# A change to a kernel

A Trainium2 kernel in Tile for eight cores. Each change is traced through the code before it is run; then its result is given, and at the end why.

## The inputs

From the reference program:

~~~python
kernel_name = 'mk_seq_preln_d1_jaxref_r8_7d34bc'
_drawn_inputs = setup_float32
def setup_float32(seed: int=0):
    np.random.seed(seed)
    _w = jnp.asarray
    def _L0_attn_setup():
        import jax, jax.numpy as jnp
        import numpy as np
        key = jax.random.key(0)
        k1, k2, k3 = jax.random.split(key, 3)
        N, S, D = (8, 256, 128)
        x = jax.random.normal(k1, (N, S, D), dtype=jnp.float32)
        std = np.sqrt(2.0 / D).astype(np.float32)
        w_lhs = jax.random.normal(k2, (1, 1, D), dtype=jnp.float32) * std
        w_rhs = jax.random.normal(k3, (1, 1, D), dtype=jnp.float32) * std
        return {'x': x, 'w_lhs': w_lhs, 'w_rhs': w_rhs}
    _L0_attn_in = _L0_attn_setup()
    def _L0_ffn_setup():
        import math
        import jax, jax.numpy as jnp
        import numpy as np
        TOP_K = 2
        _GELU_C = math.sqrt(2.0 / math.pi)
        def gelu_new(x):
            return 0.5 * x * (1.0 + jnp.tanh(_GELU_C * (x + 0.044715 * x * x * x)))
        key = jax.random.key(0)
        ks = jax.random.split(key, 6)
        B, T, C, E, H = (2, 256, 128, 8, 512)
        s_in = 1.0 / math.sqrt(C)
        s_hid = 1.0 / math.sqrt(H)
        return {'x': jax.random.normal(ks[0], (B, T, C), dtype=jnp.float32), 'router_w': jax.random.normal(ks[1], (E, C), dtype=jnp.float32) * s_in, 'w_fc': jax.random.normal(ks[2], (E, C, H), dtype=jnp.float32) * s_in, 'b_fc': jax.random.normal(ks[3], (E, H), dtype=jnp.float32) * 0.02, 'w_proj': jax.random.normal(ks[4], (E, H, C), dtype=jnp.float32) * s_hid, 'b_proj': jax.random.normal(ks[5], (E, C), dtype=jnp.float32) * 0.02}
    _L0_ffn_in = _L0_ffn_setup()
    _d = {'L0_attn_x': _L0_attn_in['x'], 'L0_attn_w_lhs': _L0_attn_in['w_lhs'], 'L0_attn_w_rhs': _L0_attn_in['w_rhs'], 'L0_ffn_router_w': _L0_ffn_in['router_w'], 'L0_ffn_w_fc': _L0_ffn_in['w_fc'], 'L0_ffn_b_fc': _L0_ffn_in['b_fc'], 'L0_ffn_w_proj': _L0_ffn_in['w_proj'], 'L0_ffn_b_proj': _L0_ffn_in['b_proj']}
    _x0 = _d['L0_attn_x']
    _d['L0_attn_x'] = jax.random.normal(jax.random.fold_in(jax.random.key(0), 1), (4, 1024, 128), dtype=_x0.dtype)
    del _x0
    return _d
def setup_float32(seed=0):
    import zlib
    import numpy as np
    out = dict(_drawn_inputs(seed))
    spreads = {}
    factors = {'L0_ffn_b_fc': 6.116, 'L0_ffn_b_proj': 4.093}
    for name, (base, spread) in spreads.items():
        noise = np.random.default_rng([zlib.crc32(name.encode()), seed]).standard_normal(out[name].shape)
        drawn = base * np.exp(spread * noise) if base else spread * noise
        out[name] = jnp.asarray(drawn.astype(out[name].dtype))
    for name, factor in factors.items():
        out[name] = (out[name] * factor).astype(out[name].dtype)
    return out
def setup_inputs():
    return {k: jnp.asarray(v).astype(jnp.bfloat16) for k, v in setup_float32(0).items()}
~~~

## The kernel

This version passes the check below.

~~~python
import concourse.bass as bass
from concourse import mybir
from concourse.masks import make_identity
F32 = mybir.dt.float32
BF = mybir.dt.bfloat16
ACT = mybir.ActivationFunctionType
ALU = mybir.AluOpType
ET = mybir.EngineType
PSUM = bass.MemoryType.PSUM
def input_shard_spec():
    return {"L0_attn_x": (("core_a", "core_b"), None, None)}
def kernel(tc, ins, outs):
    nc = tc.nc
    x = ins["L0_attn_x"]
    wl, wr = ins["L0_attn_w_lhs"], ins["L0_attn_w_rhs"]
    rw = ins["L0_ffn_router_w"]
    wfc, bfc = ins["L0_ffn_w_fc"], ins["L0_ffn_b_fc"]
    wpj, bpj = ins["L0_ffn_w_proj"], ins["L0_ffn_b_proj"]
    out = outs[0]
    with tc.tile_pool(name="sb", bufs=1) as sb, tc.tile_pool(name="wk", bufs=3) as wk, \
         tc.tile_pool(name="psA", bufs=2, space=PSUM) as psA, \
         tc.tile_pool(name="psB", bufs=2, space=PSUM) as psB, \
         tc.tile_pool(name="psC", bufs=2, space=PSUM) as psC, \
         tc.manual_schedule(engines={ET.PE, ET.Activation, ET.DVE, ET.SP}):
        S = lambda shape, dt, name: sb.tile(shape, dt, name=name)
        xs = S([128, 8, 128], BF, "xs")
        xh = x.rearrange("n (h p j) d -> p (n h) (j d)", h=2, p=128)
        nc.sync.dma_start(out=xs[:, 0:4, :], in_=xh[:, 0:1, :])
        nc.scalar.dma_start(out=xs[:, 4:8, :], in_=xh[:, 1:2, :])
        wlr = S([128, 2], BF, "wlr")
        nc.scalar.dma_start(out=wlr[:, 0:1], in_=wl.rearrange("a b d -> d (a b)"))
        nc.scalar.dma_start(out=wlr[:, 1:2], in_=wr.rearrange("a b d -> d (a b)"))
        w1r = S([128, 8, 512], BF, "w1r")
        w1b = S([128, 8, 512], BF, "w1b")
        w1 = S([128, 8, 512], BF, "w1")
        w2 = S([128, 8, 4, 128], BF, "w2")
        wfcv = wfc.rearrange("e c h -> c e h")
        for q in range(2):
            es = slice(4 * q, 4 * q + 4)
            nc.sync.dma_start(out=w1r[:, es, :], in_=wfcv[:, es, :])
            nc.sync.dma_start(out=w1b[:, es, :], in_=wfcv[0:1, es, :].broadcast_to([128, 4, 512]))
        nc.sync.dma_start(out=w2[:], in_=wpj.rearrange("e (p j) c -> p e j c", j=4))
        rws = S([8, 128], BF, "rws")
        nc.gpsimd.dma_start(out=rws[:], in_=rw[:, :])
        bps = S([8, 128], BF, "bps")
        nc.gpsimd.dma_start(out=bps[:], in_=bpj[:, :])
        nc.scalar.preload_act_table_set("natural_log_exp_and_others")
        pid = nc.vector.partition_id()
        own = nc.vector.snap((pid % 2) * 4)
        ident = S([128, 128], BF, "ident")
        make_identity(nc, ident[:])
        identf = S([128, 128], F32, "identf")
        make_identity(nc, identf[:])
        mhalf = S([128, 8], F32, "mhalf")
        nc.gpsimd.memset(mhalf[:], -0.5)
        iot = S([128, 8], F32, "iot")
        nc.gpsimd.iota(iot[:], pattern=[[1, 8]], base=0, channel_multiplier=0, allow_small_or_imprecise_dtypes=True)
        xn = S([128, 8, 130], BF, "xn")
        nc.gpsimd.memset(xn[:, :, 128:130], 1.0)
        eps = S([128, 1], F32, "eps")
        nc.gpsimd.memset(eps[:], 1e-5)
        wcol = S([128, 1], F32, "wcol")
        st = S([128, 8, 6], F32, "st")
        mv = S([128, 8, 2], F32, "mv")
        rstd = S([128, 8], F32, "rstd")
        xo = S([128, 4, 128], BF, "xo")
        kT = S([128, 8, 128], BF, "kT")
        qT = S([128, 512], BF, "qT")
        def src(k):
            off = own + k if k < 4 else (4 - own) + (k - 4)
            return xs[:, bass.ds(off, 1), :].rearrange("p a d -> p (a d)")
        def rstd_act(r, v):
            nc.scalar.activation(r, v, ACT.Ln, bias=eps[:, 0:1])
            nc.scalar.activation(r, r, ACT.Exp, scale=-0.5)
        def stats(lo, hi):
            for k in range(lo, hi):
                nc.vector.bn_stats(st[:, k, :], src(k))
            for k in range(lo, hi):
                nc.vector.bn_aggr(mv[:, k, :], st[:, k, :])
        def norm(k):
            nc.vector.tensor_scalar(xn[:, k, 0:128], src(k), mv[:, k, 0:1], rstd[:, k:k + 1],
                                    op0=ALU.subtract, op1=ALU.mult)
        stats(0, 4)
        rstd_act(rstd[:, 0:4], mv[:, 0:4, 1])
        stats(4, 8)
        rstd_act(rstd[:, 4:8], mv[:, 4:8, 1])
        nc.vector.tensor_tensor(wcol[:], wlr[:, 0:1], wlr[:, 1:2], op=ALU.mult)
        pt0 = psC.tile([128, 4, 128], BF, name="pt0", tag="c")
        for k in range(4):
            norm(k)
            nc.tensor.transpose(pt0[:, k, :], xn[:, k, 0:128], ident[:])
        nc.scalar.activation(qT[:], pt0.rearrange("p a b -> p (a b)"), ACT.Copy, scale=wcol[:, 0:1])
        nc.vector.tensor_copy(kT[:, 0:4, :], pt0[:])
        pt1 = psC.tile([128, 4, 128], BF, name="pt1", tag="c")
        for k in range(4, 8):
            norm(k)
            nc.tensor.transpose(pt1[:, k - 4, :], xn[:, k, 0:128], ident[:])
        nc.vector.tensor_copy(kT[:, 4:8, :], pt1[:])
        ex = [S([128, 8, 256], BF, f"ex{h}") for h in range(2)]
        av = [psB.tile([128, 2, 256], F32, name=f"av{h}", tag="b") for h in range(2)]
        def scores(h, g):
            sc = psA.tile([128, 4, 256], F32, name="sc", tag="a")
            for i in range(4):
                nc.tensor.matmul(sc[:, i, :], lhsT=kT[:, 4 * g + i, :], rhs=qT[:, h * 256:(h + 1) * 256],
                                 start=True, stop=True)
            nc.scalar.activation(ex[h][:, 4 * g:4 * g + 4, :], sc[:], ACT.Exp)
        def avmm(h, g):
            for t in range(4 * g, 4 * g + 4):
                for s in range(2):
                    nc.tensor.matmul(av[h][:, s, 0:129], lhsT=ex[h][:, t, s * 128:(s + 1) * 128],
                                     rhs=xn[:, t, 0:129], start=(t == 0 and s == 0), stop=(t == 7),
                                     skip_group_check=True)
        x1 = S([128, 4, 128], F32, "x1")
        rl = S([128, 4], F32, "rl")
        st2 = S([128, 4, 6], F32, "st2")
        mv2 = S([128, 4, 2], F32, "mv2")
        rs2 = S([128, 4], F32, "rs2")
        xn2 = S([128, 4, 128], BF, "xn2")
        hT = [S([128, 2, 128], BF, f"hT{h}") for h in range(2)]
        x1T = S([128, 4, 128], F32, "x1T")
        def resid(h):
            hs = slice(2 * h, 2 * h + 2)
            nc.vector.reciprocal(rl[:, hs], av[h][:, :, 128])
            for s in range(2 * h, 2 * h + 2):
                nc.vector.scalar_tensor_tensor(x1[:, s, :], in0=av[h][:, s % 2, 0:128], scalar=rl[:, s:s + 1],
                                               in1=src(s), op0=ALU.mult, op1=ALU.add)
            for s in range(2 * h, 2 * h + 2):
                nc.vector.bn_stats(st2[:, s, :], x1[:, s, :])
            for s in range(2 * h, 2 * h + 2):
                nc.vector.bn_aggr(mv2[:, s, :], st2[:, s, :])
        def rstd2(h):
            hs = slice(2 * h, 2 * h + 2)
            if h == 0:
                rstd_act(rs2[:, hs], mv2[:, hs, 1])
            else:
                nc.gpsimd.tensor_scalar(rs2[:, hs], mv2[:, hs, 1], 1e-5, None, op0=ALU.add)
                nc.gpsimd.tensor_tensor(rs2[:, hs], rs2[:, hs], mhalf[:, hs], op=ALU.pow)
        def ln2(h):
            for s in range(2 * h, 2 * h + 2):
                nc.vector.tensor_scalar(xn2[:, s, :], x1[:, s, :], mv2[:, s, 0:1], rs2[:, s:s + 1],
                                        op0=ALU.subtract, op1=ALU.mult)
            nc.vector.memset(xn2[:, 2 * h:2 * h + 2, 0:1], 1.0)
        def ln2T(h):
            pt = psC.tile([128, 2, 128], BF, name="pt2", tag="c")
            for i in range(2):
                nc.tensor.transpose(pt[:, i, :], xn2[:, 2 * h + i, :], ident[:])
            nc.vector.tensor_copy(hT[h][:], pt[:])
        rwT = S([128, 8], F32, "rwT")
        rwc = S([8, 128], F32, "rwc")
        rwm = S([8, 1], F32, "rwm")
        def router_prep():
            nc.vector.tensor_reduce(rwm[:], rws[:], axis=mybir.AxisListType.X, op=ALU.add)
            nc.vector.tensor_scalar(rwm[:], rwm[:], 1.0 / 128, None, op0=ALU.mult)
            nc.vector.tensor_scalar(rwc[:], rws[:], rwm[:, 0:1], None, op0=ALU.subtract)
            prw = psC.tile([128, 8], F32, name="prw", tag="c")
            nc.tensor.transpose(prw[:], rwc[:], identf[0:8, 0:8])
            nc.vector.tensor_copy(rwT[:], prw[:])
        top = S([128, 4, 8], F32, "top")
        tix = S([128, 4, 8], mybir.dt.uint32, "tix")
        tif = S([128, 4, 2], F32, "tif")
        dl = S([128, 4, 1], F32, "dl")
        th = S([128, 4, 1], F32, "th")
        pw = S([128, 4, 2], F32, "pw")
        r1 = S([128, 4, 8], F32, "r1")
        r2 = S([128, 4, 8], F32, "r2")
        cmb = S([128, 4, 8], F32, "cmb")
        cmbb = S([128, 4, 8], BF, "cmbb")
        acc = S([128, 4, 128], F32, "acc")
        cT = S([8, 4, 128], BF, "cT")
        lg = S([128, 4, 8], F32, "lg")
        def router_a(h):
            hs = slice(2 * h, 2 * h + 2)
            pf = psC.tile([128, 2, 128], F32, name="pf", tag="c")
            for i in range(2):
                nc.tensor.transpose(pf[:, i, :], x1[:, 2 * h + i, :], identf[:])
            nc.vector.tensor_copy(x1T[:, hs, :], pf[:])
            plg = psC.tile([128, 2, 8], F32, name="plg", tag="c")
            for i in range(2):
                nc.tensor.matmul(plg[:, i, :], lhsT=x1T[:, 2 * h + i, :], rhs=rwT[:], start=True, stop=True)
            nc.vector.tensor_copy(lg[:, hs, :], plg[:])
            for s in range(2 * h, 2 * h + 2):
                nc.vector.max(top[:, s, :], lg[:, s, :])
            nc.vector.tensor_tensor(dl[:, hs, 0], top[:, hs, 0], top[:, hs, 1], op=ALU.subtract)
            nc.vector.tensor_tensor(dl[:, hs, 0], dl[:, hs, 0], rs2[:, hs], op=ALU.mult)
            nc.scalar.activation(th[:, hs, :], dl[:, hs, :], ACT.Tanh, scale=0.5)
            for s in range(2 * h, 2 * h + 2):
                nc.vector.max_index(tix[:, s, :], top[:, s, :], lg[:, s, :])
            nc.vector.tensor_copy(tif[:, hs, :], tix[:, hs, 0:2])
            nc.vector.tensor_scalar(pw[:, hs, 0:1], th[:, hs, :], 0.5, 0.5, op0=ALU.mult, op1=ALU.add)
            nc.vector.tensor_scalar(pw[:, hs, 1:2], th[:, hs, :], -0.5, 0.5, op0=ALU.mult, op1=ALU.add)
            for s in range(2 * h, 2 * h + 2):
                nc.vector.tensor_scalar(r1[:, s, :], iot[:], tif[:, s, 0:1], pw[:, s, 0:1],
                                        op0=ALU.is_equal, op1=ALU.mult)
                nc.vector.tensor_scalar(r2[:, s, :], iot[:], tif[:, s, 1:2], pw[:, s, 1:2],
                                        op0=ALU.is_equal, op1=ALU.mult)
            nc.vector.tensor_tensor(cmb[:, hs, :], r1[:, hs, :], r2[:, hs, :], op=ALU.add)
            nc.vector.tensor_copy(cmbb[:, hs, :], cmb[:, hs, :])
        def router_b(h):
            hs = slice(2 * h, 2 * h + 2)
            pct = psC.tile([8, 2, 128], BF, name="pct", tag="c")
            for i in range(2):
                nc.tensor.transpose(pct[:, i, :], cmbb[:, 2 * h + i, :], ident[:])
            nc.vector.tensor_copy(cT[:, hs, :], pct[:])
            pbp = psC.tile([128, 2, 128], F32, name="pbp", tag="c")
            for i in range(2):
                nc.tensor.matmul(pbp[:, i, :], lhsT=cT[:, 2 * h + i, :], rhs=bps[:], start=True, stop=True)
            nc.vector.tensor_tensor(acc[:, hs, :], pbp[:], x1[:, hs, :], op=ALU.add)
        scores(0, 0)
        scores(0, 1)
        for q in range(2):
            es = slice(4 * q, 4 * q + 4)
            nc.vector.tensor_tensor(w1[:, es, :], w1r[:, es, :], w1b[:, es, :], op=ALU.subtract)
            nc.sync.dma_start(out=w1[0:1, es, :], in_=bfc[es, :].rearrange("(a e) h -> a e h", a=1))
        router_prep()
        avmm(0, 0)
        scores(1, 0)
        avmm(0, 1)
        scores(1, 1)
        resid(0)
        rstd2(0)
        nc.scalar.preload_act_table(ACT.Gelu_apprx_tanh)
        ln2(0)
        avmm(1, 0)
        avmm(1, 1)
        ln2T(0)
        resid(1)
        rstd2(1)
        mine = [S([128, 2, 128], BF, f"mine{h}") for h in range(2)]
        hb = {}
        def ffn1(h, e):
            p1 = psA.tile([128, 4, 256], F32, name="p1", tag="a")
            for j in range(4):
                nc.tensor.matmul(p1[:, j, :], lhsT=w1[:, e, j:512:4], rhs=hT[h].rearrange("p a b -> p (a b)"),
                                 start=True, stop=True)
            hh = wk.tile([128, 4, 256], BF, name="hh")
            hb[h, e] = hh
            nc.scalar.activation(hh[:], p1[:], ACT.Gelu_apprx_tanh)
        def ffn2(h, e):
            hh = hb.pop((h, e))
            p2 = psB.tile([128, 2, 128], F32, name="p2", tag="b")
            for s in range(2):
                for j in range(4):
                    nc.tensor.matmul(p2[:, s, :], lhsT=hh[:, j, s * 128:(s + 1) * 128], rhs=w2[:, e, j, :],
                                     start=(j == 0), stop=(j == 3))
            for i in range(2):
                s = 2 * h + i
                dst = mine[h][:, i, :] if e == 7 else acc[:, s, :]
                nc.vector.scalar_tensor_tensor(dst, in0=p2[:, i, :], scalar=cmb[:, s, e:e + 1],
                                               in1=acc[:, s, :], op0=ALU.mult, op1=ALU.add)
        every = [S([128, 8, 256], BF, f"every{h}") for h in range(2)]
        outv = out.rearrange("n (h p j) d -> p (n h) (j d)", h=2, p=128)
        with tc.collective(replica_groups=[list(range(8))], shared_outs=[e[:] for e in every], sems=2) as cc:
            def send(h):
                cc.remote_dma_broadcast_einops(every[h][:], mine[h].rearrange("p a b -> p (a b)"),
                                               remote_sem=cc.sems[h], repeat="R p f -> S p R f")
            def recv(h):
                cc.wait_inc(cc.sems[h], 16, acquire=[every[h][:]])
                nc.sync.dma_start(out=outv[:, :, 256 * h:256 * h + 256], in_=every[h][:])
            steps = [(h, e) for h in range(2) for e in range(8)]
            ffn1(*steps[0])
            router_a(0)
            ffn1(*steps[1])
            router_b(0)
            for i, (h, e) in enumerate(steps):
                if i + 2 < len(steps):
                    if i == 1:
                        ln2(1)
                        ln2T(1)
                        router_a(1)
                    if i == 3:
                        router_b(1)
                    ffn2(h, e)
                    ffn1(*steps[i + 2])
                else:
                    ffn2(h, e)
                if (h, e) == (0, 7):
                    send(0)
                    recv(0)
            send(1)
            recv(1)
~~~

## The check

Each version is built for the chip and then run in the instruction-level simulator with its race detector on. The run must end, and the outputs must be finite and agree with the reference within bounds. A version can fail by a data race, a semaphore race, a deadlock, NaN or inf, wrong values, a read of memory that it has not written, or a refusal by the build. The simulator fills memory that was never written with NaN and refuses most reads of bytes that still belong to an earlier tile. Tile gives a tile its slot at its first write; tiles of one tag take their slots in the order in which the code first writes them, while other ready work may be reordered; a deadlock over slots is found when the kernel is built. The race detector takes semaphore waits and drains, with what follows from them, as order. Queue order serves between TensorE's matmuls and transposes, except in the row-tile case below; on another engine it does not order a compute instruction's write after an earlier compute instruction's read, whatever the distance. It also counts as data races, when nothing orders them, two engines on one PSUM bank and 32-partition quadrant, reads included; two matmuls from different row tiles of one tiling mode into one bank and quadrant; and two Pool instructions in which different Q7 cores both read or both write the same 16 partitions, the cores being counted from each operand's start partition. A wait on an engine's compute instruction covers its earlier compute instructions. Most reads of SBUF or PSUM bytes last written under another tensor's name are refused, padding included.

## Change 1, to the kernel above

~~~diff
--- before.py
+++ after.py
@@ -28,7 +28,7 @@
         nc.sync.dma_start(out=xs[:, 0:4, :], in_=xh[:, 0:1, :])
         nc.scalar.dma_start(out=xs[:, 4:8, :], in_=xh[:, 1:2, :])
         wlr = S([128, 2], BF, "wlr")
-        nc.scalar.dma_start(out=wlr[:, 0:1], in_=wl.rearrange("a b d -> d (a b)"))
+        nc.sync.dma_start(out=wlr[:, 0:1], in_=wl.rearrange("a b d -> d (a b)"))
         nc.scalar.dma_start(out=wlr[:, 1:2], in_=wr.rearrange("a b d -> d (a b)"))
         w1r = S([128, 8, 512], BF, "w1r")
         w1b = S([128, 8, 512], BF, "w1b")
@@ -45,8 +45,9 @@
         bps = S([8, 128], BF, "bps")
         nc.gpsimd.dma_start(out=bps[:], in_=bpj[:, :])
         nc.scalar.preload_act_table_set("natural_log_exp_and_others")
-        pid = nc.vector.partition_id()
-        own = nc.vector.snap((pid % 2) * 4)
+        own = {}
+        for eng in (nc.vector, nc.scalar):
+            own[eng] = eng.snap((eng.partition_id() % 2) * 4)
         ident = S([128, 128], BF, "ident")
         make_identity(nc, ident[:])
         identf = S([128, 128], F32, "identf")
@@ -66,8 +67,8 @@
         xo = S([128, 4, 128], BF, "xo")
         kT = S([128, 8, 128], BF, "kT")
         qT = S([128, 512], BF, "qT")
-        def src(k):
-            off = own + k if k < 4 else (4 - own) + (k - 4)
+        def src(k, eng=nc.vector):
+            off = own[eng] + k if k < 4 else (4 - own[eng]) + (k - 4)
             return xs[:, bass.ds(off, 1), :].rearrange("p a d -> p (a d)")
         def rstd_act(r, v):
             nc.scalar.activation(r, v, ACT.Ln, bias=eps[:, 0:1])
@@ -84,18 +85,26 @@
         rstd_act(rstd[:, 0:4], mv[:, 0:4, 1])
         stats(4, 8)
         rstd_act(rstd[:, 4:8], mv[:, 4:8, 1])
-        nc.vector.tensor_tensor(wcol[:], wlr[:, 0:1], wlr[:, 1:2], op=ALU.mult)
         pt0 = psC.tile([128, 4, 128], BF, name="pt0", tag="c")
         for k in range(4):
             norm(k)
             nc.tensor.transpose(pt0[:, k, :], xn[:, k, 0:128], ident[:])
-        nc.scalar.activation(qT[:], pt0.rearrange("p a b -> p (a b)"), ACT.Copy, scale=wcol[:, 0:1])
         nc.vector.tensor_copy(kT[:, 0:4, :], pt0[:])
-        pt1 = psC.tile([128, 4, 128], BF, name="pt1", tag="c")
-        for k in range(4, 8):
+        nc.vector.tensor_tensor(wcol[:], wlr[:, 0:1], wlr[:, 1:2], op=ALU.mult)
+        nc.vector.tensor_scalar(qT[:], kT[:, 0:4, :].rearrange("p a b -> p (a b)"), wcol[:, 0:1], None, op0=ALU.mult)
+        nmr = S([128, 4], F32, "nmr")
+        nc.vector.scalar_tensor_tensor(nmr[:], in0=mv[:, 4:8, 0], scalar=-1.0, in1=rstd[:, 4:8],
+                                       op0=ALU.mult, op1=ALU.mult)
+        for k in (6, 7):
+            nc.scalar.activation(xn[:, k, 0:128], src(k, nc.scalar), ACT.Identity, scale=rstd[:, k:k + 1],
+                                 bias=nmr[:, k - 4:k - 3])
+        for k in (4, 5):
             norm(k)
-            nc.tensor.transpose(pt1[:, k - 4, :], xn[:, k, 0:128], ident[:])
-        nc.vector.tensor_copy(kT[:, 4:8, :], pt1[:])
+        def other_T():
+            pt1 = psC.tile([128, 4, 128], BF, name="pt1", tag="c")
+            for k in range(4, 8):
+                nc.tensor.transpose(pt1[:, k - 4, :], xn[:, k, 0:128], ident[:])
+            nc.vector.tensor_copy(kT[:, 4:8, :], pt1[:])
         ex = [S([128, 8, 256], BF, f"ex{h}") for h in range(2)]
         av = [psB.tile([128, 2, 256], F32, name=f"av{h}", tag="b") for h in range(2)]
         def scores(h, g):
@@ -116,6 +125,7 @@
         mv2 = S([128, 4, 2], F32, "mv2")
         rs2 = S([128, 4], F32, "rs2")
         xn2 = S([128, 4, 128], BF, "xn2")
+        nc.gpsimd.memset(xn2[:, :, 0:1], 1.0)
         hT = [S([128, 2, 128], BF, f"hT{h}") for h in range(2)]
         x1T = S([128, 4, 128], F32, "x1T")
         def resid(h):
@@ -137,9 +147,8 @@
                 nc.gpsimd.tensor_tensor(rs2[:, hs], rs2[:, hs], mhalf[:, hs], op=ALU.pow)
         def ln2(h):
             for s in range(2 * h, 2 * h + 2):
-                nc.vector.tensor_scalar(xn2[:, s, :], x1[:, s, :], mv2[:, s, 0:1], rs2[:, s:s + 1],
+                nc.vector.tensor_scalar(xn2[:, s, 1:128], x1[:, s, 1:128], mv2[:, s, 0:1], rs2[:, s:s + 1],
                                         op0=ALU.subtract, op1=ALU.mult)
-            nc.vector.memset(xn2[:, 2 * h:2 * h + 2, 0:1], 1.0)
         def ln2T(h):
             pt = psC.tile([128, 2, 128], BF, name="pt2", tag="c")
             for i in range(2):
@@ -168,15 +177,19 @@
         acc = S([128, 4, 128], F32, "acc")
         cT = S([8, 4, 128], BF, "cT")
         lg = S([128, 4, 8], F32, "lg")
-        def router_a(h):
+        def x1_T(h):
             hs = slice(2 * h, 2 * h + 2)
             pf = psC.tile([128, 2, 128], F32, name="pf", tag="c")
             for i in range(2):
                 nc.tensor.transpose(pf[:, i, :], x1[:, 2 * h + i, :], identf[:])
             nc.vector.tensor_copy(x1T[:, hs, :], pf[:])
+        def logits(h):
             plg = psC.tile([128, 2, 8], F32, name="plg", tag="c")
             for i in range(2):
                 nc.tensor.matmul(plg[:, i, :], lhsT=x1T[:, 2 * h + i, :], rhs=rwT[:], start=True, stop=True)
+            return plg
+        def router_a(h, plg):
+            hs = slice(2 * h, 2 * h + 2)
             nc.vector.tensor_copy(lg[:, hs, :], plg[:])
             for s in range(2 * h, 2 * h + 2):
                 nc.vector.max(top[:, s, :], lg[:, s, :])
@@ -185,16 +198,16 @@
             nc.scalar.activation(th[:, hs, :], dl[:, hs, :], ACT.Tanh, scale=0.5)
             for s in range(2 * h, 2 * h + 2):
                 nc.vector.max_index(tix[:, s, :], top[:, s, :], lg[:, s, :])
-            nc.vector.tensor_copy(tif[:, hs, :], tix[:, hs, 0:2])
-            nc.vector.tensor_scalar(pw[:, hs, 0:1], th[:, hs, :], 0.5, 0.5, op0=ALU.mult, op1=ALU.add)
-            nc.vector.tensor_scalar(pw[:, hs, 1:2], th[:, hs, :], -0.5, 0.5, op0=ALU.mult, op1=ALU.add)
-            for s in range(2 * h, 2 * h + 2):
-                nc.vector.tensor_scalar(r1[:, s, :], iot[:], tif[:, s, 0:1], pw[:, s, 0:1],
-                                        op0=ALU.is_equal, op1=ALU.mult)
-                nc.vector.tensor_scalar(r2[:, s, :], iot[:], tif[:, s, 1:2], pw[:, s, 1:2],
-                                        op0=ALU.is_equal, op1=ALU.mult)
-            nc.vector.tensor_tensor(cmb[:, hs, :], r1[:, hs, :], r2[:, hs, :], op=ALU.add)
-            nc.vector.tensor_copy(cmbb[:, hs, :], cmb[:, hs, :])
+            g = nc.gpsimd
+            g.tensor_copy(tif[:, hs, :], tix[:, hs, 0:2])
+            for q, r in ((0, r1), (1, r2)):
+                g.tensor_tensor(r[:, hs, :], iot[:].rearrange("p (a e) -> p a e", a=1).broadcast_to([128, 2, 8]),
+                                tif[:, hs, q:q + 1].broadcast_to([128, 2, 8]), op=ALU.is_equal)
+            for q, r, sg in ((0, r1, 0.5), (1, r2, -0.5)):
+                g.tensor_scalar(pw[:, hs, q:q + 1], th[:, hs, :], sg, 0.5, op0=ALU.mult, op1=ALU.add)
+                g.tensor_tensor(r[:, hs, :], r[:, hs, :], pw[:, hs, q:q + 1].broadcast_to([128, 2, 8]), op=ALU.mult)
+            g.tensor_tensor(cmb[:, hs, :], r1[:, hs, :], r2[:, hs, :], op=ALU.add)
+            g.tensor_copy(cmbb[:, hs, :], cmb[:, hs, :])
         def router_b(h):
             hs = slice(2 * h, 2 * h + 2)
             pct = psC.tile([8, 2, 128], BF, name="pct", tag="c")
@@ -205,13 +218,18 @@
             for i in range(2):
                 nc.tensor.matmul(pbp[:, i, :], lhsT=cT[:, 2 * h + i, :], rhs=bps[:], start=True, stop=True)
             nc.vector.tensor_tensor(acc[:, hs, :], pbp[:], x1[:, hs, :], op=ALU.add)
+        router_prep()
         scores(0, 0)
+        other_T()
         scores(0, 1)
-        for q in range(2):
-            es = slice(4 * q, 4 * q + 4)
-            nc.vector.tensor_tensor(w1[:, es, :], w1r[:, es, :], w1b[:, es, :], op=ALU.subtract)
+        def fold(eng, lo, hi):
+            es = slice(lo, hi)
+            eng.tensor_tensor(w1[:, es, :], w1r[:, es, :], w1b[:, es, :], op=ALU.subtract)
             nc.sync.dma_start(out=w1[0:1, es, :], in_=bfc[es, :].rearrange("(a e) h -> a e h", a=1))
-        router_prep()
+        fold(nc.vector, 0, 2)
+        fold(nc.vector, 2, 4)
+        for q in range(4, 8, 2):
+            fold(nc.gpsimd, q, q + 2)
         avmm(0, 0)
         scores(1, 0)
         avmm(0, 1)
@@ -219,62 +237,70 @@
         resid(0)
         rstd2(0)
         nc.scalar.preload_act_table(ACT.Gelu_apprx_tanh)
+        avmm(1, 0)
+        x1_T(0)
         ln2(0)
-        avmm(1, 0)
         avmm(1, 1)
         ln2T(0)
-        resid(1)
-        rstd2(1)
-        mine = [S([128, 2, 128], BF, f"mine{h}") for h in range(2)]
         hb = {}
-        def ffn1(h, e):
-            p1 = psA.tile([128, 4, 256], F32, name="p1", tag="a")
+        chunks = [(0, 2), (2, 1), (3, 1)]
+        def ffn1(c, e):
+            s0, n = chunks[c]
+            p1 = psA.tile([128, 4, n * 128], F32, name="p1", tag="a")
             for j in range(4):
-                nc.tensor.matmul(p1[:, j, :], lhsT=w1[:, e, j:512:4], rhs=hT[h].rearrange("p a b -> p (a b)"),
+                nc.tensor.matmul(p1[:, j, :], lhsT=w1[:, e, j:512:4],
+                                 rhs=hT[s0 // 2][:, s0 % 2:s0 % 2 + n, :].rearrange("p a b -> p (a b)"),
                                  start=True, stop=True)
-            hh = wk.tile([128, 4, 256], BF, name="hh")
-            hb[h, e] = hh
+            hh = wk.tile([128, 4, n * 128], BF, name="hh")
+            hb[c, e] = hh
             nc.scalar.activation(hh[:], p1[:], ACT.Gelu_apprx_tanh)
-        def ffn2(h, e):
-            hh = hb.pop((h, e))
-            p2 = psB.tile([128, 2, 128], F32, name="p2", tag="b")
-            for s in range(2):
+        def ffn2(c, e):
+            s0, n = chunks[c]
+            hh = hb.pop((c, e))
+            p2 = psB.tile([128, n, 128], F32, name="p2", tag="b")
+            for i in range(n):
                 for j in range(4):
-                    nc.tensor.matmul(p2[:, s, :], lhsT=hh[:, j, s * 128:(s + 1) * 128], rhs=w2[:, e, j, :],
+                    nc.tensor.matmul(p2[:, i, :], lhsT=hh[:, j, i * 128:(i + 1) * 128], rhs=w2[:, e, j, :],
                                      start=(j == 0), stop=(j == 3))
-            for i in range(2):
-                s = 2 * h + i
-                dst = mine[h][:, i, :] if e == 7 else acc[:, s, :]
+            for i in range(n):
+                s = s0 + i
+                dst = mine[c][:, i, :] if e == 7 else acc[:, s, :]
                 nc.vector.scalar_tensor_tensor(dst, in0=p2[:, i, :], scalar=cmb[:, s, e:e + 1],
                                                in1=acc[:, s, :], op0=ALU.mult, op1=ALU.add)
-        every = [S([128, 8, 256], BF, f"every{h}") for h in range(2)]
+        mine = [S([128, n, 128], BF, f"mine{c}") for c, (s0, n) in enumerate(chunks)]
+        every = [S([128, 8, n * 128], BF, f"every{c}") for c, (s0, n) in enumerate(chunks)]
         outv = out.rearrange("n (h p j) d -> p (n h) (j d)", h=2, p=128)
-        with tc.collective(replica_groups=[list(range(8))], shared_outs=[e[:] for e in every], sems=2) as cc:
-            def send(h):
-                cc.remote_dma_broadcast_einops(every[h][:], mine[h].rearrange("p a b -> p (a b)"),
-                                               remote_sem=cc.sems[h], repeat="R p f -> S p R f")
-            def recv(h):
-                cc.wait_inc(cc.sems[h], 16, acquire=[every[h][:]])
-                nc.sync.dma_start(out=outv[:, :, 256 * h:256 * h + 256], in_=every[h][:])
-            steps = [(h, e) for h in range(2) for e in range(8)]
+        with tc.collective(replica_groups=[list(range(8))], shared_outs=[e[:] for e in every], sems=3) as cc:
+            def send(c):
+                cc.remote_dma_broadcast_einops(every[c][:], mine[c].rearrange("p a b -> p (a b)"),
+                                               remote_sem=cc.sems[c], repeat="R p f -> S p R f")
+            def recv(c):
+                s0, n = chunks[c]
+                cc.wait_inc(cc.sems[c], 16, acquire=[every[c][:]])
+                nc.sync.dma_start(out=outv[:, :, 128 * s0:128 * (s0 + n)], in_=every[c][:])
+            steps = [(c, e) for c in range(3) for e in range(8)]
             ffn1(*steps[0])
-            router_a(0)
+            lgA = logits(0)
             ffn1(*steps[1])
-            router_b(0)
-            for i, (h, e) in enumerate(steps):
+            resid(1)
+            rstd2(1)
+            router_a(0, lgA)
+            for i, (c, e) in enumerate(steps):
                 if i + 2 < len(steps):
-                    if i == 1:
-                        ln2(1)
-                        ln2T(1)
-                        router_a(1)
-                    if i == 3:
-                        router_b(1)
-                    ffn2(h, e)
                     ffn1(*steps[i + 2])
-                else:
-                    ffn2(h, e)
-                if (h, e) == (0, 7):
-                    send(0)
-                    recv(0)
-            send(1)
-            recv(1)
+                if i == 0:
+                    router_b(0)
+                ffn2(c, e)
+                if i == 0:
+                    ln2(1)
+                    x1_T(1)
+                if i == 1:
+                    ln2T(1)
+                    lgB = logits(1)
+                if i == 2:
+                    router_a(1, lgB)
+                if i == 5:
+                    router_b(1)
+                if e == 7:
+                    send(c)
+                    recv(c)
~~~

### Trace

1. The diff, hunk by hunk.
- `wlr[:, 0:1]` now loads from the SP queue.
- `own` becomes a dict with one register value each for `nc.vector` and `nc.scalar`; `src(k, eng)` picks one.
- `qT` comes from `kT` on DVE, not `pt0` on ACT; `wcol` moves after the `kT` copy. New `nmr` [128,4]. xn tiles 6 and 7 are normalised on ACT. `pt1` goes into `other_T()`.
- xn2 column 0 is set once on Pool; `ln2` writes columns 1:128.
- `router_a` splits into `x1_T`, `logits`, `router_a`; its tail moves to Pool.
- `router_prep` moves ahead of the scores. `fold` does experts 0-3 on DVE and 4-7 on Pool, in pairs.
- Token chunks become (0,2), (2,1), (3,1), with three `mine`, three `every` and three semaphores; the step loop is reordered (psA, psB, psC, hh).

2. `wlr`. Two DMAs write different columns, `wlr[:, 0:1]` and `wlr[:, 1:2]`, and the only reader is the `wcol` multiply. That reader depends on both through tracked access, so a different issuing queue takes away no wait.

3. Dynamic reads. `own[eng] = eng.snap((eng.partition_id() % 2) * 4)` gives 0 or 4. For k = 6 on ACT, `off` is (4-0)+2 = 6 or (4-4)+2 = 2; for k = 7 it is 7 or 3. All lie inside the 8 rows of `xs`. The ACT read uses the ACT value, and `resid` calls `src(s)` with the vector default, on DVE. Whether the dict finds `nc.vector` again depends on the engine attribute being one object; no printed line suggests otherwise.

4. Values of xn 6 and 7. `nmr[:, j] = (mv[:, 4+j, 0] * -1) * rstd[:, 4+j]`. For k = 6 the bias is `nmr[:, 2:3]`, for k = 7 `nmr[:, 3:4]`: the right columns. `Identity(rstd*x - mean*rstd)` equals the DVE form up to rounding. The Trainium skill's ScalarE page states that scale and bias may be per-partition [128,1] operands, that the affine is applied before the function, and that cheap fillers such as identity are in every set. The operands are legal. Could ACT read `nmr` early? It is a tile written by DVE and read across engines, so a tracked wait precedes it. Columns 128:130 stay with the Pool memset.

5. qT. The old line scaled `pt0`; the new one scales `kT[:, 0:4, :]`, a bf16 copy of the bf16 `pt0`, by the same fp32 `wcol`. The values match, and PSUM `pt0` now has a single reader.

6. psC slots, two banks. First writes in order: pt0, prw, pt1, pf, pt2, plg(A), pct, pbp, pf, pt2, plg(B), pct, pbp.
- pt1 takes pt0's slot, freed by the `kT[:, 0:4]` copy; pf takes prw's, freed by the `rwT` copy; pt2 takes pt1's, freed by the `kT[:, 4:8]` copy; plg(A) takes pf's, freed by the `x1T` copy.
- In trip i = 0, pct takes pt2's slot, freed by the `hT[0]` copy, and pbp takes plg(A)'s, freed by `lg` in `router_a(0, lgA)`, which stands before the loop.
- pf(1) takes pct's (`cT` copy), pt2(1) pbp's (`acc` add), plg(B) pf(1)'s; at i = 5 pct(1) takes pt2(1)'s and pbp(1) takes plg(B)'s, freed by `router_a(1, lgB)` at i = 2.
Every release stands earlier in its engine's order than the write that needs it.

7. Cycle across engines around trip 0? PE order: ffn1(0), logits(0), ffn1(1), ffn1(2), router_b(0), ffn2(0). ACT order: gelu 0, gelu 1, Tanh, gelu 2. DVE order: resid(1), the `lg` copy to `max_index`, then the `cT` copy. ffn1(2) needs psA slot 0, freed by gelu 0, which needs only p1(0). Tanh needs `dl`, from plg(A) and `rs2[:, 0:2]`, both earlier. The Pool tail needs Tanh and `tix`; pct needs `cmbb`. No edge points back: gelu 2 waits for ffn1(2), which precedes pct. No cycle.

8. hh and psB. hh has three slots. In trip i, `ffn1(*steps[i + 2])` reuses the slot of step i-1, whose `ffn2` ran in trip i-1. At i = 0 three are live (0, 1, 2), which fits; the last ffn1 is at i = 21, using step 20's slot. p2(0) takes av0's slot after resid(0), p2(1) takes av1's after resid(1), which precedes router_a(0) on DVE. Good.

9. PSUM space and groups. psA slots remain 4*256*4 = 4096 bytes, two banks each; psB and psC take two banks each: 4+2+2 = 8. With n = 1, p1 is four 512-byte pieces in one bank, each a single start-and-stop matmul. The skill's PSUM page states that a first matmul clears only written-bits of the bank, not data, so completed pieces survive. p2 groups finish s by s before the next starts, so no partial sum is overwritten.

10. Chunks. c = 1 reads `hT[1][:, 0:1, :]`, c = 2 reads `hT[1][:, 1:2, :]`. `hT[1]` is written at i = 1 by `ln2T(1)`; the first use is `ffn1(1,0)` at i = 6. `acc[:, 2:4]` is written at i = 5 by router_b(1), ahead of ffn2 at i = 8. `cmb[:, 2:4]` comes from router_a(1) at i = 2. The output columns are 0:256, 256:384, 384:512: complete and disjoint.

11. xn2 column 0. `nc.gpsimd.memset(xn2[:, :, 0:1], 1.0)` covers all four rows; `ln2` now writes 1:128 only, so nothing overwrites it. The transpose reads both writers' bytes and depends on both. A bf16 start at element 1 is legal by the skill's element-alignment rule. `w1` row 0 still meets the 1.0, giving the bias; the dropped component has weight w[0]-w[0] = 0.

12. Fold. Pool reads w1r and w1b in SBUF and writes `w1[:, 4:6]`, then `w1[:, 6:8]`; the SP DMA then rewrites row 0 of the same slice, a tracked write after write. Slices are disjoint between DVE and Pool. The first ffn1 reading expert 4 depends on both.

13. Router tail on Pool. tix, th, iot, tif, pw, r1, r2 are all in SBUF, so Pool's lack of PSUM access is met. `lg`, not `plg`, feeds DVE `max`. Shapes: iot as [128,1,8] broadcast to [128,2,8]; `tif[:, hs, q:q+1]` likewise. `r = (iota == idx) * weight`, with weight 0.5+0.5th and 0.5-0.5th, as before. Every Pool operand starts at partition 0, so each Q7 core keeps its own 16 partitions: no core mismatch. The in-place `r` multiply follows its producer as a tracked dependency. Is `is_equal` accepted by the build for Pool? The Trainium skill does not say; elementwise tensor-tensor work runs there, and this remains the open risk of the step.

14. rstd2(1) on Pool fills `rs2[:, 2:4]` after resid(1); ln2(1) at the end of trip 0 reads it. `router_a(0)` reads `rs2[:, 0:2]`, written by ACT before the gelu preload. Could avmm(1,0) before x1_T(0) break order? Both are PE work on different tiles; x1 comes from resid(0), already on DVE.

15. Collective. Each chunk has its own `every[c]`, `mine[c]` and `cc.sems[c]`, and waits for 16. The count follows the senders and the broadcast form, which are unchanged; only the free size shrinks to 128 elements for c = 1 and 2. Separate semaphores mean no increment of one chunk can meet another's wait. `recv(c)` reads `every[c]` after its acquire. `mine[c]` is written at e = 7 right before `send(c)`. The total of `every` is 4+2+2 KiB, unchanged.

16. Weighing. No fault was found. The riskiest new access is the two ACT reads of `xs` through a register; `eng.snap(...)` per engine closes it, with offsets 2, 3, 6, 7 in range. The remaining doubt is builder acceptance of the Pool compare. The forecast is that the version passes.

Verdict before the run: it passes the check (chance of passing: 82 in 100).

### Result

The version was refused by the build.

~~~text
AssertionError: tensor_tensor on nc.gpsimd: is_equal with in0 dt.float32, in1 dt.float32 and out dt.float32 has no Pool-engine datapath: with a floating-point out the Pool engine runs only pow, or add, subtract and mult on floating-point inputs (neuron-cc: NCC_IBIR766 "the Pool engine only supports pow/add/subtract/mult for float TensorTensor", or NCC_IXCG966 / NCC_IXCG083 when in0 is a 32- or 64-bit integer); use nc.vector.tensor_tensor
~~~

## Trying a fix

Step 13 left this open, and the build settles it: `op=ALU.is_equal` in `g.tensor_tensor`, with float32 `iot`, `tif` and `r[:, hs, :]`, has no Pool datapath, in either trip of the loop. The compare goes back to DVE, which ran it before; Pool keeps the supported products and sum.

~~~diff
--- before.py
+++ after.py
@@ -202,6 +202,6 @@
             g.tensor_copy(tif[:, hs, :], tix[:, hs, 0:2])
             for q, r in ((0, r1), (1, r2)):
-                g.tensor_tensor(r[:, hs, :], iot[:].rearrange("p (a e) -> p a e", a=1).broadcast_to([128, 2, 8]),
-                                tif[:, hs, q:q + 1].broadcast_to([128, 2, 8]), op=ALU.is_equal)
+                nc.vector.tensor_tensor(r[:, hs, :], iot[:].rearrange("p (a e) -> p a e", a=1).broadcast_to([128, 2, 8]),
+                                        tif[:, hs, q:q + 1].broadcast_to([128, 2, 8]), op=ALU.is_equal)
             for q, r, sg in ((0, r1, 0.5), (1, r2, -0.5)):
                 g.tensor_scalar(pw[:, hs, q:q + 1], th[:, hs, :], sg, 0.5, op0=ALU.mult, op1=ALU.add)
~~~

DVE already compared these float32 values through `tensor_scalar`, and both tensor inputs start at partition 0. The new edges run from the Pool `tif` copy to DVE and back to the Pool product; that copy needs only `tix`, so no cycle arises. The other Pool float `tensor_tensor` calls use subtract, multiply, add or pow. No space is added. What remains is a fault the refusal hid further on, in the chunks, the slots or the three sends. Chance of passing: 83 in 100.

The patched version passed the check.

The run confirms that the build takes the compare on DVE and that the outputs agree; the patched version was not run on a chip. The patch removes the refused calls, and its new waits between DVE and Pool follow the data. It gives up the two compares as Pool work, and DVE now waits for Pool's `tif` copy before them. Moving that copy to DVE as well would avoid this wait; no run tested it.

## Why change 1 failed

The rule comes from the message: with a floating-point output, Pool runs `tensor_tensor` only for a short list of arithmetic operations, and a compare is not among them. Before the change the compare was a `nc.vector.tensor_scalar` with `op0=ALU.is_equal`, on another engine, and the one Pool `tensor_tensor` in the kernel's own lines used `ALU.pow`, which is allowed.

On a chip. The build refuses this version, so no program exists and nothing reaches a chip.

The trace in hindsight. Step 13 asked the right question, "Is `is_equal` accepted by the build for Pool?", and then leaned on "elementwise tensor-tensor work runs there", taking a legal instruction class for a legal operation. Step 16 carried the doubt and still forecast a pass. The printed code held a warning: the compare had been a vector `tensor_scalar`, and the only operations that the passing kernel put through Pool's arithmetic were add and pow, in `rstd2`. That every operand is `F32` was printed too. The printed code alone gives suspicion, and the engine's rule gives certainty.

Step 8 holds: it gives "step 20's slot" to the last `ffn1`, that of step 23. With three `hh` slots step 23 follows step 20, whose `ffn2` ran in trip 20. The patched version passed the check with the new chunks, slots and sends unchanged.

To carry over. When a change moves elementwise work from VectorE to Pool, check each call's operation and its input and output dtypes against what Pool accepts: a float32 `tensor_tensor` with a compare is refused, while add, subtract, mult and pow are not.
